# A change to a kernel

A Trainium2 kernel in raw Bass. Each change is traced through the code before it is run; then its result is given, and at the end why.

## The inputs

From the reference program:

~~~python
kernel_name = 'mk_gnn_resnorm_d4_gnn_r8_2c6a7d'
~~~

The reference program's inputs, by name, type and shape:

~~~text
x: float32 [12500, 32]
src: int32 [400000]
dst: int32 [400000]
edge_attr_2: float32 [400000, 2]
edge_attr_3: float32 [400000, 3]
edge_attr_5: float32 [400000, 5]
edge_weight: float32 [400000]
edge_weight1: float32 [400000, 1]
L0_gnn_W: float32 [6, 8, 8]
L1_gnn_weight: float32 [4, 4, 32, 32]
L2_gnn_g: float32 [32, 96]
L2_gnn_mu: float32 [3, 2]
L2_gnn_sigma: float32 [3, 2]
L2_gnn_root: float32 [32, 32]
L2_gnn_bias: float32 [32]
L3_gnn_w1: float32 [1, 64]
L3_gnn_b1: float32 [64]
L3_gnn_w2: float32 [64, 384]
L3_gnn_b2: float32 [384]
~~~

## The kernel

This version passes the check below. Parts that the changes do not touch are left out, as marked.

~~~python
import concourse.bass as bass
from concourse import mybir
from contextlib import ExitStack
import math
F32 = mybir.dt.float32
I32 = mybir.dt.int32
U32 = mybir.dt.uint32
BF16 = mybir.dt.bfloat16
ALU = mybir.AluOpType
ACT = mybir.ActivationFunctionType
AX = mybir.AxisListType
N, E = 12500, 400000
P = 128
TP = E // P
NP, NJ = 125, 100
T = 25
# ... lines 17 to 22 left out
QA = 0.3162277638912201
QB = 0.18257418274879456
QC = 0.3651483654975891
# ... lines 26 to 37 left out
def nth4(i, k):
    return i + 1 + k // 4
# ... lines 40 to 44 left out
    def up(self, by=1):
        self.n += by
        return self.h
    def now(self):
        return self.n
def gnn_kernel(nc, x, src, dst, ea2, ea3, ea5, ew, ew1, W0, W1, G2, MU, SG, ROOT, BIAS, w1, b1, w2, b2, out):
    ctx = ExitStack()
    with ctx:
        ctx.enter_context(nc.allow_non_contiguous_dma(reason="small strided loads of weights and block heads"))
        def sb(name, shape, dt=F32):
            return ctx.enter_context(nc.sbuf_tensor("s_" + name, shape, dt))
# ... lines 56 to 58 left out
        def sem(name):
            if name not in sems:
                sems[name] = ctx.enter_context(nc.semaphore("m_" + name))
            return sems[name]
# ... lines 63 to 84 left out
        io125 = sb("io125", [P, 125])
# ... lines 86 to 119 left out
        psall = ctx.enter_context(nc.psum_tensor("psall", [P, 4096], F32))
        ps = [psall[:, 512 * i:512 * i + 512] for i in range(8)]
        dv = Count(sem("dv"))
# ... lines 123 to 139 left out
        bj = lambda a: a[0:NP, :].unsqueeze(2).to_broadcast([NP, NJ, 32])
        CB = NB // P
        cv = Carve()
        dsti, dstf, q2 = cv(TP, I32), cv(TP), cv(TP)
        cv = Carve(17900)
# ... lines 145 to 154 left out
        for layer in (0, 2):
            cv = Carve(15400 if layer == 0 else 0)
            S = 512 if layer == 0 else 384
            tb[layer] = (cv(128), [cv(S) for _ in range(4)], [cv(NP) for _ in range(2)])
        cv = Carve(10350)
# ... lines 160 to 164 left out
        assert cv.at <= 15400
        TOP = ARENA - 9400
        ct = Carve(TOP)
        hi, lo = ct(TP), ct(TP)
        O = [ct(320).bitcast(BF16).rearrange("p (s b) -> p s b", s=5)[:, :, 0:125] for _ in range(5)]
        tm = ct(640).rearrange("p (s b) -> p s b", s=5)[:, :, 0:125]
        trib, ntrib, oneb = (ct(64).bitcast(BF16) for _ in range(3))
        zr = ct(640)
        h5 = hi.rearrange("p (t s) -> p s t", s=5)
        iop = ps[7][:, 256:381]
        iob = iop.unsqueeze(1).to_broadcast([P, 5, 125])
        R5s = psall[:, 0:640].rearrange("p (s b) -> p s b", s=5)[:, :, 0:125]
        swa, spos = dsti.bitcast(F32), q2
        swi = lo.bitcast(I32)
        cv = Carve()
        kc = cv(Q1)
        hb_ = cv(625)
        tot, tls, cum, bst = cv(125), cv(125), cv(125), cv(125)
        tid_i, tid = cv(27, I32), cv(27)
# ... lines 184 to 187 left out
        assert cv.at <= TOP
        hv = hb_.rearrange("p (s b) -> p s b", s=5)
        cv = Carve()
# ... lines 191 to 194 left out
        S1.at = [cv(2 * T) for _ in range(4)]
        S1.si = [cv(32 * (T + 1)) for _ in range(2)]
        S1.so = [cv(32 * (T + 1)) for _ in range(2)]
        S1.siv = [a.rearrange("p (f t) -> p f t", f=32) for a in S1.si]
        S1.sov = [a.rearrange("p (f t) -> p f t", f=32) for a in S1.so]
# ... lines 200 to 208 left out
        assert cv.at <= TOP
        S1.tv = ps[7][:, 0:4 * T]
        S1.cen = ps[7][:, 200:204]
        S1.mr = psall[:, 2048:2048 + 32 * (T + 1)]
        S1.mrv = S1.mr.rearrange("p (f t) -> p f t", f=32)
        QUADS = [(4 * g, 4) for g in range(6)] + [(24, 1)]
        cv = Carve()
# ... lines 216 to 225 left out
        assert cv.at <= ARENA
        class Layer:
            pass
        def part(a, o, n, t=T):
            return a[:, o:o + t * n].rearrange("p (t c) -> p t c", t=t)
        cv = Carve()
        L0 = Layer()
        L0.CW = 128
        L0.gb = [cv(T * 128) for _ in range(3)]
        L0.idx = [cv(T, U32) for _ in range(3)]
        L0.at = [cv(T * 9) for _ in range(3)]
        L0.si = [cv(32 * (T + 1)) for _ in range(2)]
        L0.so = [cv(32 * (T + 1)) for _ in range(2)]
# ... lines 239 to 251 stand in the diff
        cv = Carve()
        L2 = Layer()
        TB = T * B2
        L2.CW = 96
        L2.gb = [cv(T * 96) for _ in range(B2)]
# ... lines 257 to 260 left out
        L2.siv = L2.si.rearrange("p (f t) -> p f t", f=32)
        L2.sit = L2.siv[:, :, 1:T + 1].rearrange("p f t -> p t f")
        L2.dirs, L2.at, L2.YS = cv(TB * 3), cv(TB * 2), cv(TB * 9)
        L2.DF, L2.GS, L2.SQ, L2.n2 = part(cv(TB * 6), 0, 6, TB), part(cv(TB * 3), 0, 3, TB), part(cv(TB * 3), 0, 3, TB), part(cv(TB), 0, 1, TB)
        L2.half, L2.rs, L2.sx, L2.rxy = part(cv(TB), 0, 1, TB), part(cv(TB), 0, 1, TB), part(cv(TB), 0, 1, TB), part(cv(TB * 2), 0, 2, TB)
        L2.fa, L2.fb = part(cv(TB * 2), 0, 2, TB), part(cv(TB * 2), 0, 2, TB)
        L2.so = [cv(32 * (T + 1)) for _ in range(B2)]
        L2.sov = [a.rearrange("p (f t) -> p f t", f=32) for a in L2.so]
        L2.GSP = part(ps[6], 0, 3, TB)
        mr = [psall[:, 1024 * a:1024 * a + 32 * (T + 1)] for a in (1, 2)]
        mrv = [a.rearrange("p (f t) -> p f t", f=32) for a in mr]
        last_so = {0: L0.sov[0], 2: L2.sov[B2 - 1]}
        cv = Carve()
# ... lines 274 to 278 left out
        L3.ds = [cv(P * T) for _ in range(2)]
# ... lines 280 to 297 left out
        L3.rot = psall[:, 2760:2760 + T * 24]
        L3.vs = ps[6][:, 288:480]
        frp = [ps[7][:, 225 * a:225 * a + 225].rearrange("p (t c j) -> p t c j", t=T, c=3) for a in range(2)]
# ... lines 301 to 304 left out
        def after(e):
            e.wait_ge(dv.h, dv.now())
# ... lines 307 to 337 left out
        def vector_heads(e):
# ... lines 339 to 342 left out
            e.tensor_copy(io125[:, :], io_i).then_inc(dv.up(), 1)
# ... lines 344 to 347 left out
            e.tensor_tensor(ohh, hhi.unsqueeze(2).to_broadcast([P, CB, 125]), io125[:, :].unsqueeze(1).to_broadcast([P, CB, 125]), ALU.is_equal).then_inc(dv.up(), 1)
            e.tensor_tensor(ohl, hlo.unsqueeze(2).to_broadcast([P, CB, NJ]), io125[:, 0:NJ].unsqueeze(1).to_broadcast([P, CB, NJ]), ALU.is_equal).then_inc(dv.up(), 1)
            mk["heads"] = dv.n
            e.wait_ge(sem("pe_setup"), 1)
            e.tensor_copy(hh[0:NP], ps[6][0:NP, 256:256 + NJ]).then_inc(dv.up(), 1)
# ... lines 353 to 356 left out
            e.tensor_copy(pidf[0:NP, :], ps[6][0:NP, 400:401]).then_inc(dv.up(), 1)
# ... lines 358 to 365 left out
        def vector_between(e):
# ... lines 367 to 388 left out
            e.tensor_tensor(mask[:, 1:TP], dstf[:, 1:TP], dstf[:, 0:TP - 1], ALU.is_equal).then_inc(dv.up(), 1)
            vector_search(e, 24, 29)
            e.tensor_scalar(q2, dstf, dstf[:, 0:1], None, ALU.is_equal).then_inc(dv.up(), 1)
# ... lines 392 to 402 left out
            at = [37]
# ... lines 404 to 413 left out
        def vector_ends(e):
# ... lines 415 to 436 left out
            e.tensor_scalar(bcf[0:NP], cnt[0:NP, :], 0.0, float(2 * E), ALU.is_equal, ALU.mult).then_inc(dv.up(), 1)
# ... lines 438 to 442 left out
            e.tensor_scalar(junk[0:NP, 0:NJ], cnt[0:NP, :], 0.0, None, ALU.is_equal).then_inc(dv.up(), 1)
# ... lines 444 to 462 left out
            ka, kq = N1 * C3 * Y0, N1 * QC * Y2B
# ... lines 464 to 468 left out
                e.scalar_tensor_tensor(out=wr[:, b_, :, 1], in0=w11[:, :, :, 2], scalar=f, in1=w11[:, :, :, 0], op0=ALU.mult, op1=ALU.add).then_inc(dv.up(), 1)
                after(e)
                e.tensor_scalar(wr[:, b_, :, 1], wr[:, b_, :, 1], ka, None, ALU.mult).then_inc(dv.up(), 1)
        def vector_runs(e):
            e.wait_ge(sem("pe_setup"), 3)
            e.tensor_scalar(mfix[:, :], ps[6][:, 128:256], dlast, None, ALU.is_equal).then_inc(dv.up(), 1)
            after(e)
            e.tensor_tensor(mfix[:, :], mfix[:, :], tri[:, :], ALU.mult).then_inc(dv.up(), 1)
        def onehot(e, n, sl):
            return e.tensor_tensor(O[sl], h5[:, :, bass.ds(n, 1)].to_broadcast([P, 5, 125]), iob, ALU.is_equal)
        def vector_starts(e):
            e.tensor_copy(hb_.rearrange("p (s b) -> p s b", s=5), R5s).then_inc(dv.up(), 1)
            after(e)
            e.tensor_reduce(tot, hv.rearrange("p s b -> p b s"), AX.X, ALU.add).then_inc(dv.up(), 1)
            after(e)
            e.tensor_scalar(tot, tot, 127.0, None, ALU.add).then_inc(dv.up(), 1)
            after(e)
            e.tensor_copy(tli, tot).then_inc(dv.up(), 1)
# ... lines 487 to 507 left out
            for b in range(0, 125, 25):
                after(e)
                e.tensor_tensor(
                    big.rearrange("p (t b) -> p t b", t=27), cum[0:NP, b:b + 25].unsqueeze(1).to_broadcast([NP, 27, 25]),
                    tid[0:NP].unsqueeze(2).to_broadcast([NP, 27, 25]), ALU.is_le).then_inc(dv.up(), 1)
# ... lines 513 to 521 left out
            e.tensor_scalar(lst[0:NP, 0:1], ps[6][0:NP, 0:1], -1.0, None, ALU.add).then_inc(dv.up(), 1)
            e.tensor_scalar(lst[0:NP, 1:2], ps[6][0:NP, 1:2], 0.0, float(5 * E), ALU.is_equal, ALU.mult).then_inc(dv.up(), 1)
            e.tensor_scalar(gof[0:NP, 3:4], ps[6][0:NP, 1:2], -1.0, ps[6][0:NP, 0:1], ALU.mult, ALU.add).then_inc(dv.up(), 1)
# ... lines 525 to 538 left out
            e.tensor_scalar(var[0:NP, 0:32], io125[0:NP, 0:32], float(Q1), lst[0:NP, 0:1], ALU.mult, ALU.add).then_inc(dv.up(), 1)
# ... lines 540 to 542 left out
            e.tensor_tensor(xr[:, 1:Q1], kc[:, 1:Q1], kc[:, 0:Q1 - 1], ALU.is_equal).then_inc(dv.up(), 1)
# ... lines 544 to 548 left out
        def vector_chunk1(e, c, i, k):
            s4, s2 = k % 4, k % 2
            n0 = dv.n
            def up(ins, name=None):
                ins.then_inc(dv.up(), 1)
                if name:
                    ST[name] = dv.n - n0
            def prev():
                e.wait_ge(dv.h, c * PER1 + (mk["base1"] + dv.n - n0))
            so_ = S1.sov[s2][:, :, 1:T + 1].rearrange("p f t -> p t f")
            xb = S1.xb.rearrange("p (t b f) -> p t b f", t=T, b=4)
            tv = S1.tv.rearrange("p (t b) -> p t b", t=T)
            tu = S1.tu.rearrange("p (t a) -> p t a", t=T)
            pq, pi, pa, ai = S1.pq, S1.pi, S1.pa, S1.adr[s4].bitcast(I32)
            pay = S1.pay[s4].rearrange("p (t c) -> p t c", c=33)
            def outer(t0, t1, name):
                up(e.tensor_tensor(xb[:, t0:t1], so_[:, t0:t1].unsqueeze(2).to_broadcast([P, t1 - t0, 4, 32]),
                                   tv[:, t0:t1].unsqueeze(3).to_broadcast([P, t1 - t0, 4, 32]), ALU.mult), name)
            def row(q):
                e.wait_ge(sem("rk"), c * 10 + (2 * q + 2))
                up(onehot(e, c * 5 + q, q), f"oh{q}")
            def rank(q):
                e.wait_ge(sem("rk"), c * 10 + (2 * q + 11))
                prev()
                up(e.tensor_tensor(tm, O[q], R5s, ALU.mult), f"tm{q}")
                prev()
                up(e.tensor_reduce(pq[:, 5 * q:5 * q + 5].unsqueeze(2), tm, AX.X, ALU.add))
            def mix(g):
                t0, n = QUADS[g]
                yb = (k + g) % 2
                y = ps[2 + yb][:, 0:128 * n].rearrange("p (t o a) -> p t o a", t=n, a=4)
                w = S1.yw[yb][:, 0:128 * n]
                e.wait_ge(sem("p1_y"), c * 7 + (g + 3))
                up(e.tensor_tensor(w.rearrange("p (t o a) -> p t o a", t=n, a=4), y,
                                   tu[:, t0:t0 + n].unsqueeze(2).to_broadcast([P, n, 32, 4]), ALU.mult), f"mx{g}")
                prev()
                up(e.tensor_reduce(pay[:, t0:t0 + n, 0:32], w.rearrange("p (t o a) -> p t o a", t=n, a=4), AX.X, ALU.add))
            e.wait_ge(sem(f"at1_{s4}"), nth4(0 if i is None else i, k) * 16)
            e.wait_ge(sem("p1_b"), c * 2 + 2)
            up(e.tensor_tensor(S1.tent.rearrange("p (q m) -> p q m", m=4), S1.at[s4].unsqueeze(2).to_broadcast([P, 2 * T, 4]),
                               S1.cen.unsqueeze(1).to_broadcast([P, 2 * T, 4]), ALU.subtract), "tent")
            up(e.tensor_copy(S1.siv[s2][:, :, 0:1], S1.sov[1 - s2][:, :, T:T + 1]))
# ... lines 591 to 603 left out
            e.wait_ge(sem(f"sc{s4}"), (0 if i is None else i * 400) + (416 if k == 4 else 16))
# ... lines 605 to 622 left out
            up(e.tensor_copy(pq, pi))
            prev()
            up(e.scalar_tensor_tensor(out=pa, in0=pq, scalar=float(NT1), in1=pa, op0=ALU.mult, op1=ALU.add))
            prev()
            up(e.tensor_copy(S1.adr[s4], pa), "adr")
            assert dv.n - n0 == PER1, dv.n - n0
        def vector_spread(e):
            e.memset(S1.mrv[:, :, 0:1], 0.0).then_inc(dv.up(), 1)
            e.tensor_copy(S1.cen, cst[:, 0:4]).then_inc(dv.up(), 1)
            for a in range(2):
                e.memset(S1.so[a], 0.0).then_inc(dv.up(), 1)
            barrier(e, "vector")
            mk["base1"] = dv.n
            vector_chunk1(e, 0, None, 0)
            with e.Fori(0, 31) as i:
                for k in range(1, 5):
# ... lines 639 to 647 left out
        def vector_rows2(e, c, i, k, b):
# ... lines 649 to 651 left out
            e.tensor_tensor(F1.OHv[b], numbers2(k, b).to_broadcast([P, 4, 5, NJ]),
                            iop[:, 0:NJ].unsqueeze(1).unsqueeze(1).to_broadcast([P, 4, 5, NJ]), ALU.is_equal).then_inc(dv.up(), 1)
        def vector_sums2(e, c, i, k, b):
# ... lines 655 to 659 left out
            for j in range(5):
# ... lines 661 to 663 left out
                e.scalar_tensor_tensor(out=F1.row[s2][:, NJ * t:NJ * t + NJ], in0=so_far, scalar=F1.ms[s2][:, t:t + 1],
                                       in1=ps[(k + b) % 4][:, NJ * j:NJ * j + NJ], op0=ALU.mult, op1=ALU.add).then_inc(dv.up(), 1)
        def vector_chunk2(e, c, i, k):
            i_ = 0 if i is None else i
            vector_rows2(e, c, i_, k, 0)
            if i is None:
# ... lines 670 to 695 left out
        def vector_root(e, b):
# ... lines 697 to 699 left out
            e.tensor_tensor(to, fr, biasg[0:NP, :].unsqueeze(1).to_broadcast([NP, nj, 32]), ALU.add).then_inc(dv.up(), 1)
        def vector_table2(e, b):
            j0, nj = PARTS[b]
            after(e)
            for n in range(j0, j0 + nj):
                xrv = xr[0:NP, 32 * n:32 * n + 32]
# ... lines 706 to 713 stand in the diff
            e.wait_ge(dv.h, v0(c, "S"))
# ... lines 715 to 764 stand in the diff
            e.wait_ge(dv.h, v0(c, "g"))
            e.tensor_reduce(S[:, :, 8:32], w7.rearrange("p m t c -> p t c m"), AX.X, ALU.add)
            e.tensor_reduce(S[:, :, 0:8], w4, AX.X, ALU.add).then_inc(dv.up(), 1)
        def vector_edges0(e):
            e.wait_ge(sem("t0_out"), NJ)
            for s in range(4):
                e.wait_ge(sem(f"t0_st{s}"), 16 * (7 if s == 0 else 6))
            e.tensor_copy(iop, io125[:, :]).then_inc(dv.up(), 1)
# ... lines 773 to 778 stand in the diff
            with e.Fori(0, 31) as i:
                for k in range(1, 5):
                    vector_chunk0(e, i * 4 + k, i, k)
            dv.n = mk["base0"] + 125 * PER0
            vector_scan0(e, 124, 0).then_inc(dv.up(), 1)
# ... lines 784 to 789 left out
        def vector_frames(e, i, ph, step):
            Y = L2.YS.rearrange("p (t c j) -> p t c j", t=TB, c=3)
            a3 = L2.dirs.rearrange("p (t d) -> p t d", d=3)
            a2 = L2.at.rearrange("p (t d) -> p t d", d=2)
# ... lines 794 to 797 left out
            if ph == 0:
# ... lines 799 to 801 left out
                return e.tensor_tensor(DV, bm2(a2, 3), mug[:, :].rearrange("p (k d) -> p k d", k=3).unsqueeze(1).to_broadcast([P, TB, 3, 2]), ALU.subtract)
# ... lines 803 to 805 left out
            if ph == 2:
                return e.tensor_tensor(DF, DF, sgg[:, :].unsqueeze(1).to_broadcast([P, TB, 6]), ALU.mult)
# ... lines 808 to 894 left out
        def vector_chunk3(e, c, i, k, first=False, last=False):
# ... lines 896 to 904 left out
            def mul(g):
# ... lines 906 to 911 left out
                if g in ONPE:
                    m = 3 * ONPE.index(g)
                    e.tensor_tensor(
                        L3.prodA[:, m:m + 3], Rg[:, :, 0:256].rearrange("p t (v b) -> p t v b", v=16),
                        L3.G[s2][:, t0:t0 + n].unsqueeze(3).to_broadcast([P, n, 16, 16]), ALU.mult).then_inc(dv.up(), 1)
                    e.tensor_tensor(
                        L3.prodE[:, 2 * m:2 * m + 6], Rg[:, :, 256:384].unsqueeze(2).to_broadcast([P, n, 2, 128]),
                        L3.GE[s2][:, t0:t0 + n].rearrange("p t a v -> p (t a) v").unsqueeze(3).to_broadcast([P, 2 * n, 16, 8]), ALU.mult).then_inc(dv.up(), 1)
# ... lines 920 to 923 left out
                e.tensor_tensor(
                    pr[:, :, 0:256].rearrange("p t (b v) -> p t b v", v=16), Rg[:, :, 0:256].rearrange("p t (b v) -> p t b v", v=16),
                    L3.G[s2][:, t0:t0 + n].unsqueeze(2).to_broadcast([P, n, 16, 16]), ALU.mult).then_inc(dv.up(), 1)
                e.tensor_tensor(
                    pr[:, :, 256:512], Rg[:, :, 256:384].unsqueeze(2).to_broadcast([P, n, 2, 128]),
                    L3.GE[s2][:, t0:t0 + n].rearrange("p t a v -> p (t a) v").unsqueeze(2).to_broadcast([P, 2 * n, 8, 16]), ALU.mult).then_inc(dv.up(), 1)
# ... lines 930 to 936 left out
            def along(j):
# ... lines 938 to 940 left out
                if j == 0:
                    e.wait_ge(sem(f"g3_{(k + 1) % 4}"), nth4(i, k + 1) * 400)
# ... lines 943 to 1057 left out
        def vector_norm(e, layer, b):
            j0, nj = PARTS[b]
            X, A, Q = (a[0:NP, 32 * j0:32 * (j0 + nj)] for a in (xs, agg, ta))
# ... lines 1061 to 1125 left out
        def scalar_table(e, layer):
            _, st, xT = tb[layer]
            w = 128 if layer == 0 else 96
            def turned(g):
# ... lines 1130 to 1133 left out
                e.activation(xT[s], ps[6 + s][:, 0:NP], ACT.Copy).then_inc(sem(f"t{layer}_xT"), 1)
            turned(0)
            for g in range(25):
# ... lines 1137 to 1140 left out
                for q in range(4):
# ... lines 1142 to 1145 left out
                    e.activation(st[g % 4][0:NP, w * q:w * q + w], ps[n % 6][0:NP, 0:w], ACT.Copy).then_inc(sem(f"t{layer}_out"), 1)
        def scalar_chunk1(e, c, i, k):
            i_ = 0 if i is None else i
            s4, s2 = k % 4, k % 2
            e.wait_ge(sem(f"sc{s4}"), (0 if i is None else i * 400) + (416 if k == 4 else 16))
            e.activation(S1.pay[s4].rearrange("p (t c) -> p t c", c=33)[:, :, 32:33], lo[:, bass.ds(c * T, T)].unsqueeze(2), ACT.Copy).then_inc(sem("p1_lo"), 1)
            e.wait_ge(sem(f"inj1_{s4}"), nth4(i_, k) * 16)
# ... lines 1153 to 1158 left out
            e.activation(S1.mrv[:, :, 1:T + 1], mask[:, bass.ds(c * T, T)].unsqueeze(1).to_broadcast([P, 32, T]), ACT.Copy).then_inc(sem("p1_si"), 1)
# ... lines 1160 to 1163 left out
            for d, o_ in ((1, S1.tv), (0, S1.tu)):
                e.activation(o_.rearrange("p (t m) -> p t m", t=T), te[:, :, d], ACT.Relu, scale=-1.0 / H3C, bias=ones[:, 0:1]).then_inc(sem("p1_b"), 1)
            for g, (t0, n) in enumerate(QUADS):
# ... lines 1167 to 1169 left out
                e.activation(S1.xT[xb][:, 0:128 * n], ps[6][:, 0:128 * n], ACT.Copy).then_inc(sem("p1_x"), 1)
        def scalar_spread(e):
# ... lines 1172 to 1175 left out
            e.activation(S1.wt.rearrange("p (o a) -> p o a", a=4), S1.wl.rearrange("p (a o) -> p o a", a=4), ACT.Copy).then_inc(sem("p1_w"), 1)
# ... lines 1177 to 1181 left out
        def scalar_chunk2(e, c, i, k):
            s2 = k % 2
            e.wait_ge(dv.h, v2_sum(c - 2, 4))
            e.activation(F1.ms[s2], xr[:, bass.ds(c * T, T)], ACT.Copy).then_inc(sem("q_m"), 1)
            e.wait_ge(sem(f"ro1_{s2}"), nth2(0 if i is None else i, k) * 16)
            for b in (3,) if k % 2 else (2, 3):
# ... lines 1188 to 1193 left out
                e.activation(F1.OH[b], F1.OH[b], ACT.Relu, scale=-1.0, bias=ones[:, 0:1]).then_inc(sem("q_a"), 1 + k % 2)
# ... lines 1195 to 1212 left out
        def scalar_hidden3(e, i, k, c):
# ... lines 1214 to 1216 left out
            e.activation(L3.HS[s2][0:64], L3.ds[s2][0:64], ACT.Relu, scale=w1c[:, 0:1], bias=w1c[:, 1:2]).then_inc(sem("ac_h"), 1)
        def scalar_frames3(e, i, k):
            s2 = k % 2
            e.wait_ge(sem(f"fr3_{s2}"), nth2(i, k) * 16)
            e.activation(ps[7][:, 225 * s2:225 * s2 + 225], L3.fr[s2], ACT.Copy).then_inc(sem("ac_M"), 1)
        def scalar_split3(e, c, k):
# ... lines 1223 to 1229 left out
            e.activation(GE[:, :, :, 8:16], gv[:, :, 1:3], ACT.Copy).then_inc(sem("ac_G"), 1)
# ... lines 1231 to 1235 left out
        def scalar_vectors3(e, c, k):
            e.wait_ge(sem("pe_b"), c + 2)
            e.activation(L3.sit[(k - 1) % 2][:, :, 8:32], L3.rot.rearrange("p (t f) -> p t f", t=T), ACT.Copy).then_inc(sem("ac_B"), 1)
        def scalar_sums3(e, c, k):
# ... lines 1240 to 1242 left out
            e.activation(to[:, :, 0:3, 16:32], L3.vs[:, 96:192].rearrange("p (a t c) -> p a t c", a=2, t=3), ACT.Copy).then_inc(sem("ac_V"), 1)
        def scalar_row3(e, c, i, k):
# ... lines 1245 to 1247 left out
            e.activation(L3.row[p2].rearrange("p (t f) -> p t f", t=T), L3.so[p2][:, :, 1:T + 1].rearrange("p f t -> p t f"), ACT.Copy).then_inc(sem("rowc3"), 1)
            e.wait_ge(sem("rowc3"), c + 2)
            at = (c - 1) * (T * 32)
            e.dma_start(scan_d.rearrange("(p t) f -> p (t f)", p=P)[:, at:at + T * 32] if isinstance(c, int) else
                        scan_d.rearrange("(p t) f -> p (t f)", p=P)[:, bass.ds(at, T * 32)], L3.row[p2]).then_inc(sem(f"rowd3_{p2}"), 16)
        def scalar_chunk3(e, c, i, k, first=False, last=False):
            if not first:
                scalar_part3(e, c, k)
            e.activation(L3.mr[k % 2][:, :, 1:T + 1], mask[:, bass.ds(c * T, T)].unsqueeze(1).to_broadcast([P, 32, T]), ACT.Copy)
# ... lines 1257 to 1290 left out
        def scalar_mask(e, c, a, layer):
            e.activation(mrv[a][:, :, 1:T + 1], mask[:, bass.ds(c * T, T)].unsqueeze(1).to_broadcast([P, 32, T]), ACT.Copy).then_inc(sem(f"am{layer}"), 1)
        def scalar_row0(e, c, i, k, s2):
            e.wait_ge(dv.h, v0(c, "ready"))
            e.wait_ge(sem(f"rowd0_{s2}"), nth2(i, k) * 16)
            e.activation(L0.row[s2].rearrange("p (t f) -> p t f", t=T), L0.sov[s2][:, :, 1:T + 1].rearrange("p f t -> p t f"), ACT.Copy).then_inc(sem("rowc0"), 1)
            e.wait_ge(sem("rowc0"), c + 1)
# ... lines 1298 to 1313 stand in the diff
            e.wait_ge(sem("rowd0_0"), 16 * (63 + 1))
            e.wait_ge(sem("rowd0_1"), 16 * (62 + 1))
        def scalar_chunk2l(e, i, k, last):
            c = i * B2 + k
            e.wait_ge(dv.h, vl2(i, k, 0))
# ... lines 1319 to 1322 left out
            if not last and k == 4:
                e.wait_ge(dv.h, vl2(i, 4, 1))
                e.activation(L2.GSP, L2.GS, ACT.Exp, scale=-0.5).then_inc(sem("ac_gs"), 1)
            e.wait_ge(dv.h, vl2(i, k, 3))
            e.wait_ge(sem(f"rowd2_{k}"), i * 16 + 16)
            e.activation(L2.row[k].rearrange("p (t f) -> p t f", t=T), L2.sov[k][:, :, 1:T + 1].rearrange("p f t -> p t f"), ACT.Copy).then_inc(sem("rowc2"), 1)
            e.wait_ge(sem("rowc2"), c + (B2 + 1))
            at = c * (T * 32)
            e.dma_start(scan_d.rearrange("(p t) f -> p (t f)", p=P)[:, at:at + T * 32] if isinstance(at, int) else
                        scan_d.rearrange("(p t) f -> p (t f)", p=P)[:, bass.ds(at, T * 32)], L2.row[k]).then_inc(sem(f"rowd2_{k}"), 16)
        def scalar_edges2(e):
# ... lines 1334 to 1340 left out
            e.activation(L2.GSP, L2.GS, ACT.Exp, scale=-0.5).then_inc(sem("ac_gs"), 1)
# ... lines 1342 to 1352 left out
        def scalar_ends_of(e, layer):
# ... lines 1354 to 1356 left out
            for b, (j0, nj) in enumerate(PARTS):
                if layer != 1 or b < 2:
                    scalar_root(e, layer, b)
                if layer == 2:
                    e.wait_ge(dv.h, mk[2, "xs", b])
                    fr, to = (a[0:NP, 32 * j0:32 * (j0 + nj)].rearrange("p (n f) -> p n f", f=32) for a in (xs, xr))
                    e.activation(to[:, :, 0:8], fr[:, :, 0:8], ACT.Copy)
                    e.activation(to[:, :, 8:32].rearrange("p n (j v) -> p n j v", j=3), fr[:, :, 8:32].rearrange("p n (v j) -> p n j v", j=3), ACT.Copy).then_inc(sem("t3_in"), 1)
# ... lines 1365 to 1382 left out
        def tensor_heads(e):
# ... lines 1384 to 1388 left out
            e.matmul(ps[6][0:NP, 400:401], tri[0:NP, 0:NP], hcum[0:NP, NJ - 1:NJ], start=True, stop=True).then_inc(sem("pe_setup"), 1)
        def tensor_runs(e):
            e.wait_ge(dv.h, mk["dg"])
            e.matmul(ps[6][:, 128:256], ones[:, :], dg, start=True, stop=True).then_inc(sem("pe_setup"), 1)
        def tensor_table(e, layer):
# ... lines 1394 to 1398 left out
            for g in range(25):
                s = g % 2
                for h in ((0, 1) if g == 0 else (g + 1,)):
                    if h > 1:
                        e.wait_ge(sem(f"t{layer}_xT"), h - 1)
                    if h < 25:
                        if layer == 2:
                            e.wait_ge(dv.h, mk[1, "xs", min(h // 6, 3)])
                        e.transpose(ps[6 + h % 2][:, 0:NP], xs[0:NP, 128 * h:128 * h + 128], ident[0:NP, 0:NP]).then_inc(sem(f"t{layer}_tr"), 1)
                e.wait_ge(sem(f"t{layer}_xT"), g + 1)
                for q in range(4):
# ... lines 1410 to 1415 left out
                    e.matmul(ps[n % 6][0:NP, 0:128], xT[s][32 * q:32 * q + 32], wt[32 * q:32 * q + 32], start=True, stop=True).then_inc(sem(f"t{layer}_mm"), 1)
# ... lines 1417 to 1419 left out
        def tensor_starts(e):
# ... lines 1421 to 1423 left out
            e.matmul(ps[6][0:125, 0:1], cum[0:1, :], ones[0:1, 0:1], start=True, stop=True).then_inc(sem("pe_til"), 1)
            e.matmul(ps[6][0:125, 1:2], tls[0:1, :], ones[0:1, 0:1], start=True, stop=True).then_inc(sem("pe_til"), 1)
        def tensor_chunk1(e, c, k):
# ... lines 1427 to 1441 left out
            def before(q):
                e.wait_ge(dv.h, v1(c, f"oh{q}"))
                both(e, trib, O[q], False).then_inc(sem("rk"), 1)
            def behind(q):
                e.wait_ge(dv.h, v1(c, f"tm{q}"))
                both(e, ntrib, O[q], False).then_inc(sem("rk"), 1)
# ... lines 1448 to 1469 left out
        def tensor_chunk0(e, c):
            e.wait_ge(dv.h, v0(c, "oh"))
            for q in range(5):
                m = both(e, oneb, O[q], False)
            m.then_inc(sem("cnt_pe"), 1)
# ... lines 1475 to 1574 left out
            both(e, ones[0:1, :], zr[0:1].rearrange("p (a b) -> p a b", a=5)[:, :, 0:125], True).then_inc(sem("cnt_pe"), 1)
# ... lines 1576 to 1664 left out
        def gpsimd_chunk3(e, c, i, k):
# ... lines 1666 to 1670 left out
            for t in range(T):
                e.indirect_dma_start(
                    L3.gb[s][:, t], None, T3_d, bass.IndirectOffsetOnAxis(ap=L3.idx[s][:, t:t + 1], axis=0)).then_inc(sem(f"g3_{s}"), 16)
# ... lines 1674 to 1680 left out
        def gpsimd_chunk0(e, c, i, k):
            s = k % 4
            e.wait_ge(sem(f"ix_{s}"), nth4(0 if i is None else i, k) * 16)
            held(e)
            e.wait_ge(dv.h, v0(c - 4, "g"))
            held(e)
            for t in range(T):
                e.indirect_dma_start(
                    L0.gb[s][:, t * 128:(t + 1) * 128], None, T0_d,
                    bass.IndirectOffsetOnAxis(ap=L0.idx[s][:, t:t + 1], axis=0)).then_inc(sem(f"g_{s}"), 16)
# ... lines 1691 to 1698 left out
        def gpsimd_edges2(e):
            barrier(e, "gpsimd")
            with e.Fori(0, IT2) as i:
                for k in range(B2):
# ... lines 1703 to 1706 left out
                    for t in range(T):
                        e.indirect_dma_start(
                            L2.gb[k][:, t * 96:(t + 1) * 96], None, T2_d,
                            bass.IndirectOffsetOnAxis(ap=L2.idx[k][:, t:t + 1], axis=0)).then_inc(sem(f"g_{k}"), 16)
        def gpsimd_ends_of(e, layer):
# ... lines 1712 to 1714 left out
            if layer != 1:
                e.indirect_dma_start(frow[:, :], None, scan_d, bass.IndirectOffsetOnAxis(ap=fe[:, 0:1], axis=0)).then_inc(sem(f"frow{layer}"), 16)
                e.wait_ge(dv.h, mk[layer, "frow"])
                e.indirect_dma_start(scan_d, bass.IndirectOffsetOnAxis(ap=fe[:, 0:1], axis=0), frow[:, :], None).then_inc(sem(f"frow{layer}"), 16)
# ... lines 1719 to 1721 left out
            if layer == 1:
                for f in range(32):
                    e.indirect_dma_start(
                        agg[:, NJ * f:NJ * f + NJ], None, fold_d,
                        bass.IndirectOffsetOnAxis(ap=endb[:, f:f + 1], axis=0), bounds_check=P * Q1 - 1, oob_is_err=False).then_inc(sem("ng1"), 16)
                return
            for b, (j0, nj) in enumerate(PARTS):
                for j in range(j0, j0 + nj):
                    e.indirect_dma_start(
                        agg[:, 32 * j:32 * j + 32], None, scan_d,
                        bass.IndirectOffsetOnAxis(ap=endi[:, j:j + 1], axis=0), bounds_check=E - 1, oob_is_err=False).then_inc(sem(f"ng_{b}"), 16)
            if layer == 0:
                for b, (j0, nj) in enumerate(PARTS):
                    e.wait_ge(dv.h, mk[0, "xs", b])
                    if b == 2:
                        e.wait_ge(sem("st_x1"), 64)
                        e.indirect_dma_start(frow[:, :], None, X1_d, bass.IndirectOffsetOnAxis(ap=d0i[:, :].bitcast(U32), axis=0)).then_inc(sem("ld_d0"), 16)
                        for s in range(4):
                            e.indirect_dma_start(
                                S1.pay[s][:, 0:32], None, scan_d, bass.IndirectOffsetOnAxis(ap=fe[:, 0:1], axis=0)).then_inc(sem(f"sc{s}"), 16)
# ... lines 1742 to 1794 left out
        def sync_chunk1(e, c, k):
# ... lines 1796 to 1798 left out
            e.dma_start(S1.inj[s4], inj_d[0:E, :].rearrange("(p t) f -> p (t f)", p=P)[:, bass.ds(c * (32 * T), 32 * T)]).then_inc(sem(f"inj1_{s4}"), 16)
            e.wait_ge(dv.h, v1(c - 4, "tent"))
            e.sem_inc(idle2, 1)
            e.dma_start(S1.at[s4], ea2.rearrange("(p t) d -> p (t d)", p=P)[:, bass.ds(c * (2 * T), 2 * T)]).then_inc(sem(f"at1_{s4}"), 16)
# ... lines 1803 to 1808 left out
        def sync_chunk2(e, c, k):
# ... lines 1810 to 1812 left out
            e.dma_start(F1.rows[s2].rearrange("p (g w) -> p g w", g=4),
                        pay_d.rearrange("(p g q) c -> p g (q c)", p=P, g=4)[:, :, bass.ds(c * (33 * T), 33 * T)]).then_inc(sem(f"ro1_{s2}"), 16)
# ... lines 1815 to 1820 left out
        def sync_rows3(e, c, i, k):
# ... lines 1822 to 1824 left out
            e.dma_start(L3.idx[s].bitcast(I32), src_v[:, bass.ds(c * T, T)]).then_inc(sem(f"ix3_{s}"), 16)
        def sync_attr3(e, c, k):
            s = k % 2
            e.dma_start(L3.fr[s], Y_d[:, bass.ds(c * (T * 9), T * 9)]).then_inc(sem(f"fr3_{s}"), 16)
            e.dma_start(L3.ds[s][0:64], ew_d.rearrange("(o c) -> o c", o=1)[:, bass.ds(c * (P * T), P * T)].to_broadcast([64, P * T])).then_inc(sem(f"ds3_{s}"), 16)
        def sync_edges3(e):
            with e.Fori(0, 31) as i:
                for k in range(1, 5):
                    c = i * 4 + k
                    sync_rows3(e, c, i, k)
                    e.wait_ge(sem("ac_M"), c)
                    e.sem_inc(idle2, 1)
                    e.wait_ge(sem("ac_h"), c)
                    e.sem_inc(idle2, 1)
# ... lines 1839 to 1851 stand in the diff
                lo_, n = i * (106 * 33) + (14 + 27 * (k - 1) - (k == 4)) * 33, 26 + (k < 3)
            e.dma_start(pay_d.rearrange("(p t) c -> p (t c)", p=P)[:, bass.ds(lo_, 33 * n)], agg[:, 0:33 * n]).then_inc(sem("fill_p"), 16)
            e.dma_start(inj_d[0:E, :].rearrange("(p t) f -> p (t f)", p=P)[:, bass.ds(c * 800, 800)], agg[:, 924:1724]).then_inc(sem("fill_z"), 16)
        def sync_edges0(e):
            sync_chunk0(e, 0, None, 0)
# ... lines 1857 to 1862 stand in the diff
            e.dma_start(L2.at, ea2.rearrange("(p t) d -> p (t d)", p=P)[:, bass.ds(i * (TB * 2), TB * 2)]).then_inc(sem("at2"), 16)
            e.dma_start(L2.dirs, ea3.rearrange("(p t) d -> p (t d)", p=P)[:, bass.ds(i * (TB * 3), TB * 3)]).then_inc(sem("dr2"), 16)
        def sync_index2(e, i, k):
            e.dma_start(L2.idx[k].bitcast(I32), src_v[:, bass.ds(i * TB + k * T, T)]).then_inc(sem(f"ix_{k}"), 16)
        def sync_after2(e, i, k, n):
            e.wait_ge(dv.h, vl2(i, k, n))
            e.sem_inc(idle2, 1)
        def sync_edges2(e):
# ... lines 1871 to 1879 left out
            with e.Fori(0, IT2 - 2) as i:
                for k in range(B2):
# ... lines 1882 to 1885 left out
                    if k == 4:
                        e.dma_start(Y_d[:, bass.ds((i + 1) * (TB * 9), TB * 9)], L2.YS).then_inc(sem("yst"), 16)
# ... lines 1888 to 1963 left out
~~~

## The check

Each version is built for the chip and then run in the instruction-level simulator with its race detector on. The run must end, and the outputs must be finite and agree with the reference within bounds. A version can fail by a data race, a semaphore race, a deadlock, NaN or inf, wrong values, a read of memory that it has not written, or a refusal by the build. The simulator fills memory that was never written with NaN and refuses most reads of bytes that still belong to an earlier tile.

## Change 1, to the kernel above

~~~diff
--- before.py
+++ after.py
@@ -239,13 +239,15 @@
         L0.row = [cv(32 * T) for _ in range(2)]
         L0.work = cv(7 * T * 24 + T * 32)
         L0.bm = part(cv(T), 0, 1)
+        L0.q08 = part(cv(2 * T), 0, 2)
         assert cv.at <= 21400, cv.at
         cv = Carve(21400)
         L0.gb.append(cv(T * 128))
         L0.at.append(cv(T * 9))
         L0.idx.append(cv(T, U32))
         assert cv.at <= TOP, cv.at
-        L0.s1x, L0.sn, L0.Q, L0.a0 = part(ps[6], 0, 5), part(ps[6], 125, 3), part(ps[6], 200, 9), part(ps[6], 425, 1)
+        L0.s1x, L0.sn, L0.a0 = ([part(a, o, n) for a in (ps[6][:, 0:225], psall[:, 640:865])] for o, n in ((0, 5), (125, 3), (200, 1)))
+        L0.Q = [part(a, 0, 9) for a in (ps[6][:, 225:450], ps[7][:, 0:225])]
         L0.siv = [a.rearrange("p (f t) -> p f t", f=32) for a in L0.si]
         L0.sov = [a.rearrange("p (f t) -> p f t", f=32) for a in L0.so]
         L0.sit = [a[:, :, 1:T + 1].rearrange("p f t -> p t f") for a in L0.siv]
@@ -706,8 +708,8 @@
                 e.wait_ge(sem("t2_out"), n + 1)
                 e.tensor_tensor(xrv, xrv, ps[n % 6][0:NP, 96:128], ALU.add).then_inc(dv.up(), 1)
                 mk["t2", n] = dv.n
-        PER0 = 5
-        AT0 = {"ready": 1, "turned": 2, "oh": 3, "g": 4, "S": 5}
+        PER0 = 6
+        AT0 = {"ready": 1, "oh": 2, "bm": 3, "q8": 4, "g": 5, "S": 6}
         def v0(c, name):
             return c * PER0 + (mk["base0"] + AT0[name])
         def vector_scan0(e, c, s2):
@@ -715,50 +717,50 @@
             e.wait_ge(sem("am0"), c + 1)
             e.wait_ge(sem("rowc0"), c + 1)
             return e.tensor_tensor_scan(L0.so[s2], mr[s2], L0.si[s2], 0.0, ALU.mult, ALU.add)
+        def l0_in(s, o, w_):
+            return L0.at[s][:, o * T:(o + w_) * T].rearrange("p (t c) -> p t c", t=T)
+        def vector_middle0(e, s):
+            return e.tensor_scalar(L0.bm, l0_in(s, 4, 5)[:, :, 2:3], -QB, None, ALU.mult)
+        def vector_corners0(e, s):
+            a2 = l0_in(s, 4, 5)
+            e.scalar_tensor_tensor(out=L0.q08[:, :, 0:1], in0=a2[:, :, 4:5], scalar=-QA, in1=L0.bm, op0=ALU.mult, op1=ALU.add)
+            return e.scalar_tensor_tensor(out=L0.q08[:, :, 1:2], in0=a2[:, :, 4:5], scalar=QA, in1=L0.bm, op0=ALU.mult, op1=ALU.add)
         def vector_chunk0(e, c, i, k):
-            s, s2 = k % 4, k % 2
-            tv = lambda o, w_: L0.at[s][:, o * T:(o + w_) * T].rearrange("p (t c) -> p t c", t=T)
+            s, s2, sn_ = k % 4, k % 2, (k + 1) % 4
             g0 = L0.gb[s].rearrange("p (t c) -> p t c", t=T)
             S = L0.sit[s2]
-            a0, a1, a2 = L0.a0, L0.s1x[:, :, 0:3], tv(4, 5)
+            s1x, sn, Q, a0 = L0.s1x[s2], L0.sn[s2], L0.Q[s2], L0.a0[s2]
+            a1 = s1x[:, :, 0:3]
             w7 = L0.work[:, 0:7 * T * 24].rearrange("p (m t c) -> p m t c", m=7, t=T)
             w4 = L0.work[:, 7 * T * 24:].rearrange("p (t u m) -> p t u m", t=T, u=8)
-            s1x, sn, Q, bm = L0.s1x, L0.sn, L0.Q, L0.bm
             if i is not None:
-                vector_scan0(e, c - 1, 1 - s2)
-            e.wait_ge(sem(f"at0_{s}"), nth4(0 if i is None else i, k) * 48)
-            e.tensor_copy(a0, tv(0, 1))
-            e.tensor_copy(s1x[:, :, 0:3], tv(1, 3))
-            e.tensor_copy(s1x[:, :, 3:5], tv(1, 3)[:, :, 0:2]).then_inc(dv.up(), 1)
+                vector_scan0(e, c - 1, 1 - s2).then_inc(dv.up(), 1)
+            else:
+                e.tensor_copy(L0.siv[1][:, :, 0:1], L0.sov[0][:, :, T:T + 1]).then_inc(dv.up(), 1)
             e.wait_ge(sem("cnt_pe"), c + 1)
-            for q in range(3):
-                onehot(e, c * 5 + q, q)
-            e.wait_ge(dv.h, v0(c, "ready"))
-            e.tensor_copy(L0.siv[s2][:, :, 0:1], L0.sov[1 - s2][:, :, T:T + 1])
-            e.tensor_scalar(sn, s1x[:, :, 2:5], -1.0, None, ALU.mult)
-            for o0, st_, f in ((2, 4, 0), (1, 2, 1), (5, 2, 3)):
-                e.tensor_scalar(Q[:, :, o0:o0 + st_ + 1:st_], a2[:, :, f:f + 1].to_broadcast([P, T, 2]), QA, None, ALU.mult)
-            e.tensor_scalar(Q[:, :, 4:5], a2[:, :, 2:3], QC, None, ALU.mult)
-            e.tensor_scalar(bm, a2[:, :, 2:3], -QB, None, ALU.mult).then_inc(dv.up(), 1)
-            for q in range(3, 5):
-                onehot(e, c * 5 + q, q)
-            e.wait_ge(dv.h, v0(c, "turned"))
-            e.scalar_tensor_tensor(out=Q[:, :, 0:1], in0=a2[:, :, 4:5], scalar=-QA, in1=bm, op0=ALU.mult, op1=ALU.add)
-            e.scalar_tensor_tensor(out=Q[:, :, 8:9], in0=a2[:, :, 4:5], scalar=QA, in1=bm, op0=ALU.mult, op1=ALU.add).then_inc(dv.up(), 1)
+            for q in range(5):
+                m = onehot(e, c * 5 + q, q)
+            m.then_inc(dv.up(), 1)
+            e.wait_ge(sem(f"at0_{sn_}"), nth4(0 if i is None else i, k + 1) * 48)
+            vector_middle0(e, sn_).then_inc(dv.up(), 1)
             A2_ = g0[:, :, 8:16]
             A1_ = g0[:, :, 16:40]
             A3_ = g0[:, :, 40:64].rearrange("p t (u c) -> p t u c", c=3)
             A5_ = g0[:, :, 64:88].rearrange("p t (u c) -> p t u c", c=3)
             A4_ = g0[:, :, 88:128].rearrange("p t (u c) -> p t u c", c=5)
             wu = lambda n: w7[:, n].rearrange("p t (u c) -> p t u c", c=3)
+            e.wait_ge(dv.h, v0(c, "ready"))
+            e.wait_ge(sem("ac_q0"), c + 1)
             e.wait_ge(sem(f"g_{s}"), nth4(0 if i is None else i, k) * 400)
+            e.tensor_copy(L0.siv[s2][:, :, 0:1], L0.sov[1 - s2][:, :, T:T + 1])
             e.tensor_tensor(w7[:, 0], A1_, a0.to_broadcast([P, T, 24]), ALU.mult)
             e.tensor_tensor(wu(1), b3(A2_, 3), bm2(a1, 8), ALU.mult)
             e.tensor_tensor(wu(2), A4_[:, :, :, 2:5], bm2(s1x[:, :, 1:4], 8), ALU.mult)
             e.tensor_tensor(wu(3), A4_[:, :, :, 1:4], bm2(sn, 8), ALU.mult)
+            e.wait_ge(dv.h, v0(c, "bm"))
+            vector_corners0(e, sn_).then_inc(dv.up(), 1)
             e.tensor_tensor(w4[:, :, :, 0], g0[:, :, 0:8], a0.to_broadcast([P, T, 8]), ALU.mult)
             e.tensor_tensor(w4[:, :, :, 1:4], A3_, bm2(a1, 8), ALU.mult)
-            e.wait_ge(dv.h, v0(c, "oh"))
             for j in range(3):
                 m = e.tensor_tensor(wu(4 + j), A5_[:, :, :, j:j + 1].to_broadcast([P, T, 8, 3]), bm2(Q[:, :, 3 * j:3 * j + 3], 8), ALU.mult)
             m.then_inc(dv.up(), 1)
@@ -773,6 +775,10 @@
             for a in range(2):
                 e.memset(mrv[a][:, :, 0:1], 0.0).then_inc(dv.up(), 1)
                 e.memset(L0.so[a], 0.0).then_inc(dv.up(), 1)
+            e.wait_ge(sem("at0_0"), 48)
+            vector_middle0(e, 0).then_inc(dv.up(), 1)
+            after(e)
+            vector_corners0(e, 0).then_inc(dv.up(), 1)
             after(e)
             mk["base0"] = dv.n
             vector_chunk0(e, 0, None, 0)
@@ -1298,16 +1304,36 @@
             at = (c - 1) * (T * 32)
             e.dma_start(scan_d.rearrange("(p t) f -> p (t f)", p=P)[:, at:at + T * 32] if isinstance(c, int) else
                         scan_d.rearrange("(p t) f -> p (t f)", p=P)[:, bass.ds(at, T * 32)], L0.row[s2]).then_inc(sem(f"rowd0_{s2}"), 16)
+        def scalar_coef0(e, c, i, k):
+            s, b = k % 4, k % 2
+            a1, a2 = l0_in(s, 1, 3), l0_in(s, 4, 5)
+            s1x, sn, Q = L0.s1x[b], L0.sn[b], L0.Q[b]
+            e.wait_ge(sem(f"at0_{s}"), nth4(0 if i is None else i, k) * 48)
+            if i is not None:
+                e.wait_ge(dv.h, v0(c - 2, "g"))
+            e.activation(L0.a0[b], l0_in(s, 0, 1), ACT.Copy)
+            e.activation(s1x[:, :, 0:3], a1, ACT.Copy)
+            e.activation(s1x[:, :, 3:5], a1[:, :, 0:2], ACT.Copy)
+            e.activation(sn[:, :, 0:1], a1[:, :, 2:3], ACT.Copy, scale=-1.0)
+            e.activation(sn[:, :, 1:3], a1[:, :, 0:2], ACT.Copy, scale=-1.0)
+            for o0, st_, f in ((2, 4, 0), (1, 2, 1), (5, 2, 3)):
+                e.activation(Q[:, :, o0:o0 + st_ + 1:st_], a2[:, :, f:f + 1].to_broadcast([P, T, 2]), ACT.Copy, scale=QA)
+            e.activation(Q[:, :, 4:5], a2[:, :, 2:3], ACT.Copy, scale=QC)
+            if i is not None:
+                e.wait_ge(dv.h, v0(c - 1, "q8"))
+            e.activation(Q[:, :, 0:9:8], L0.q08, ACT.Copy).then_inc(sem("ac_q0"), 1)
         def scalar_edges0(e):
             e.sem_inc(sem("rowc0"), 1)
             for a in range(2):
                 e.sem_inc(sem(f"rowd0_{a}"), 16)
             e.wait_ge(dv.h, mk["base0"])
             scalar_mask(e, 0, 0, 0)
+            scalar_coef0(e, 0, None, 0)
             with e.Fori(0, 31) as i:
                 for k in range(1, 5):
                     c = i * 4 + k
                     scalar_mask(e, c, k % 2, 0)
+                    scalar_coef0(e, c, i, k)
                     scalar_row0(e, c, i, k - 1, 1 - k % 2)
             e.wait_ge(dv.h, mk["end0"])
             scalar_row0(e, 125, 31, 0, 0)
@@ -1839,13 +1865,15 @@
                     sync_attr3(e, c + 1, k + 1)
             e.wait_ge(sem("fr3_1"), 16 * 63)
             e.wait_ge(sem("ds3_1"), 16 * 63)
+        def sync_attr0(e, s, c):
+            for o, w_, a_ in ((0, 1, ew1), (1, 3, ea3), (4, 5, ea5)):
+                e.dma_start(L0.at[s][:, o * T:(o + w_) * T], a_.rearrange("(p t) d -> p (t d)", p=P)[:, bass.ds(c * (T * w_), T * w_)]).then_inc(sem(f"at0_{s}"), 16)
         def sync_chunk0(e, c, i, k):
             s = k % 4
             e.wait_ge(dv.h, v0(c - 4, "g"))
             e.sem_inc(idle2, 1)
             e.dma_start(L0.idx[s].bitcast(I32), src_v[:, bass.ds(c * T, T)]).then_inc(sem(f"ix_{s}"), 16)
-            for o, w_, a_ in ((0, 1, ew1), (1, 3, ea3), (4, 5, ea5)):
-                e.dma_start(L0.at[s][:, o * T:(o + w_) * T], a_.rearrange("(p t) d -> p (t d)", p=P)[:, bass.ds(c * (T * w_), T * w_)]).then_inc(sem(f"at0_{s}"), 16)
+            sync_attr0(e, s, c)
             if i is None:
                 lo_, n = 0, 14
             else:
@@ -1857,6 +1885,9 @@
             with e.Fori(0, 31) as i:
                 for k in range(1, 5):
                     sync_chunk0(e, i * 4 + k, i, k)
+            e.wait_ge(dv.h, v0(121, "g"))
+            sync_attr0(e, 1, 0)
+            e.wait_ge(sem("at0_1"), 32 * 48)
             e.wait_ge(sem("fill_p"), 125 * 16)
             e.wait_ge(sem("fill_z"), 125 * 16)
         def sync_attr2(e, i):
~~~

### Trace

1. The diff in order:
   - L0.q08: 50 words of SBUF. L0.s1x, sn, a0 become pairs: bank 6 columns 0:225 and psall 640:865 (bank 1). L0.Q becomes a pair: ps[6] 225:450 and ps[7] 0:225.
   - PER0 goes from 5 to 6, with a new AT0 map.
   - vector_chunk0 loses the coefficient copies, gains `vector_middle0` and `vector_corners0` for the next chunk, and gets waits on `ac_q0` and `at0_{sn_}`.
   - vector_edges0: a prologue for chunk 0, +2 on dv.
   - scalar_coef0 on ScalarE: ten writes to PSUM per chunk, and ac_q0 +1.
   - sync_attr0 factored out; one extra load into slot 1 after the loop.

2. Space. 9600 (gb) + 75 (idx) + 675 (at) + 1664 + 1664 (si, so) = 13678 words. `row` adds 1600 (15278), `work` 5000 (20278), bm 25, q08 50: 20353 words. The bound is 21400. It fits by 1047 words.

3. Operands. Each set is 125 + 75 + 25 = 225 columns, and Q is 225. Set 1 ends at 865, below mr at 1024, and starts at 640, just past R5s. ps[7] 0:225 is below iop at 256. The new ScalarE writes are fp32 with SBUF sources. DVE products still take one PSUM tensor each.

4. Values. Slices 2:7:4, 1:4:2, 5:8:2, then 4:5, then 0:9:8 cover Q elements {2,6}, {1,3}, {5,7}, 4, {0,8}: all nine, with the old scales QA, QC and the old corners. The old sn was minus s1x[2:5] = -(a1[2], a1[0], a1[1]); the new two writes give the same. ACTIVATE computes func(scale*in+bias), so Copy with scale is the product.

5. Counts. Per chunk: scan (or the chunk-0 copy) 1, last onehot 2, bm 3, corners 4, last product 5, final reduce 6. This agrees with AT0 and PER0. In chunk 0 the copy of so[0] into si[1] column 0 moves zeros and is rewritten by chunk 1.

6. Could `at0_{sn_}` be waited with a wrong number? Chunk 0 waits at0_1 >= 48: the first load. i=0, k=3 waits at0_0 >= 2*48: loads 0 and 4. i=15, k=4 (chunk 64) waits at0_1 >= 17*48: chunks 1,5,...,65 are 17 loads. The last, chunk 124, waits at0_1 >= 32*48, and chunks 1..121 give only 31. The extra `sync_attr0(e, 1, 0)` supplies the 32nd. It waits v0(121,"g"), which DVE reaches without it. Closed.

7. Is at[s] overwritten while read? The load of c waits v0(c-4,"g"). DVE passes that only after `ac_q0` >= c-3, that is after ScalarE finished coef(c-4); DVE's own reads of that slot were in chunk c-5. The extra load into slot 1 after g(121) has the same cover.

8. Prologue cycle? DVE waits at0_0 >= 48 before base0. With X the count before edges0's increments, base0 = X+7, and sync's chunk 0 waits base0-19 = X-12, already passed. Chunk 3 waits base0-1, reached after middle0, which needs slot 0 only. The old gate for chunk 0 was X+5-16 = X-11, so the early load moves by one increment; chunk 1 stays at X-6 and later ones move later. What stands at X-12 is left out, so that step of one cannot be tested further.

9. q08. DVE writes it in the prologue; ScalarE starts after base0. In chunk c DVE waits `ac_q0` >= c+1 before corners overwrite it, and ac_q0 is on the very activation that reads it. ScalarE for c waits v0(c-1,"q8"). Both directions are ordered. bm: `v0(c,"bm")` precedes the corners; the next middle0 comes after the waits on g and S, so after the old corners.

10. PSUM sets. coef(c) waits v0(c-2,"g"), the last reader of set c%2; DVE reads after ac_q0 >= c+1. For c=1 the wait is base0-1. ScalarE's queue is strict FIFO, and the one increment on the last write follows the other writes. Closed by bytes.

11. Engine cycle in the loop? ScalarE: mask(c), coef(c), row0(c). coef(c) needs q8(c-1); DVE reaches that with ready(c-1), ac_q0 of c-1, and the gather. DVE's scan(c-1) in chunk c needs rowc0 >= c, given by row0(c-1), issued before mask(c). row0(c) waits ready(c), now the scan's own increment. No ring; the tail scan(124) with row0(125) keeps its shape.

12. Carry. `tensor_copy(L0.siv[s2]...)` now follows the wait on ready, so it reads the finished scan(c-1). The next scan of that buffer waits S. Ordered.

13. Banks. R5s covers 0:637, so its fifth block is in bank 1, beside set 1. PE in chunk c starts after oh, while DVE reads set 1 for odd c, and while ScalarE may write set 1 for c+1. Bank 7: ScalarE writes Q[1] while DVE onehots read iop. No bytes overlap, but no line orders these pairs. The Trainium skill states that two engines on one bank and quadrant at once collide whatever the addresses. On the chip this is a genuine exposure. Does the check act on it without byte overlap? The passing kernel puts both halves of frp in bank 7, filled by ScalarE in alternation, and begins L3.rot at 2760 in the middle of bank 5, across into bank 6. That suggests byte-level tracking, but the waits around those are partly left out, so it is not proof. This stays open.

14. has_written: ScalarE writes do not touch the bits, and the counting matmuls address only R5s columns, so set 1 in bank 1 keeps its data.

15. Weighing. Bytes, counts, the last wait and the queues all close. The riskiest new access is set 1 of the coefficients: its bytes are closed by `v0(c - 2, "g")` and `ac_q0`, but its bank is shared with PE and with iop. The forecast is a pass, with a bank conflict as the main alternative.

Verdict before the run: it passes the check (chance of passing: 66 in 100).

### Result

The version failed with a data race.

~~~text
PsumBankConflict: PSUM bank conflict (core 0): Activation WRITE(psall) and the earlier PE WRITE(psall) both use PSUM bank 1, partitions 0-31, and nothing orders them: the earlier instruction is PE instruction #154 and engine Activation is only synchronized with PE instructions through #152.
Prior Instruction I-6983 :  PE Matmult out=[dt.float32@psall_set+512:[[4096, 128], [1, 125]]] in=[dt.float32@s_arena_set+34494:[[34700, 1], [1, 125]], dt.float32@s_ones_set:[[128, 1], [1, 128]]] start_tensor_calc=True stop_tensor_calc=True tile_size=(32, 128) tile_position=(0, 0)  update:S[m_cnt_pe]++1
Current Instruction I-4829 : ACT Activation wait:S[m_dv]>=R[Activation_tmp_4826] out=[dt.float32@psall_set+840:[[4096, 128], [1, 25]]] in=[dt.float32@s_arena_set+9900:[[34700, 128], [1, 25]], 0, 1, 0] func=ActivationFunctionType.Copy 
~~~

## Trying a fix

Step 13 of the trace found this fault. The write at `psall` 840 is `L0.a0[1]` (640 + 200), and the PE write at 512 is the fifth `R5s` block, both in bank 1. The same slip is `L0.Q[1]` beside `iop` in bank 7.

~~~diff
--- before.py
+++ after.py
@@ -241,4 +241,5 @@
         L0.bm = part(cv(T), 0, 1)
         L0.q08 = part(cv(2 * T), 0, 2)
+        L0.odd = cv(450)
         assert cv.at <= 21400, cv.at
         cv = Carve(21400)
@@ -247,6 +248,6 @@
         L0.idx.append(cv(T, U32))
         assert cv.at <= TOP, cv.at
-        L0.s1x, L0.sn, L0.a0 = ([part(a, o, n) for a in (ps[6][:, 0:225], psall[:, 640:865])] for o, n in ((0, 5), (125, 3), (200, 1)))
-        L0.Q = [part(a, 0, 9) for a in (ps[6][:, 225:450], ps[7][:, 0:225])]
+        L0.s1x, L0.sn, L0.a0 = ([part(a, o, n) for a in (ps[6][:, 0:225], L0.odd[:, 0:225])] for o, n in ((0, 5), (125, 3), (200, 1)))
+        L0.Q = [part(a, 0, 9) for a in (ps[6][:, 225:450], L0.odd[:, 225:450])]
         L0.siv = [a.rearrange("p (f t) -> p f t", f=32) for a in L0.si]
         L0.sov = [a.rearrange("p (f t) -> p f t", f=32) for a in L0.so]
~~~

The odd set leaves PSUM, so ScalarE no longer touches bank 1 or bank 7 for it. The even set stays in bank 6, where `v0(c - 2, "g")` and `ac_q0` order both directions. SBUF use becomes 20353 + 450 = 20803 words, under 21400. The new risk is an earlier or later user of those words in left-out lines, or an untested ordering that the first fault hid, such as the load gate at X-12. Both seem less likely than a pass. Chance of passing: 80 in 100.

The patched version passed the check.

The run confirms that the odd set no longer meets an unordered engine in PSUM, and that words 20353 to 20802 are free enough for the check; the patched version was not run on a chip. The patch cures both bank clashes and keeps the double-buffered ScalarE coefficients. It gives up PSUM for the odd set, so products of odd chunks read two SBUF inputs. Free space there was a guess at left-out lines.

## Why change 1 failed

Two engines in one bank and quadrant need an order between them even where the columns are disjoint; the rule is in the message and in the Trainium skill's PSUM page.

The first pair is not one of step 13's per-chunk pairs. The PE instruction belongs to the opening `both(e, ones[0:1, :], zr..., True)`. The coefficients are those of chunk 1, where ScalarE has waited on DVE's count only up to base0: `mk["base0"]`, then `v0(c - 2, "g")` = base0 - 1. In this phase the printed DVE wait on `cnt_pe` comes after base0, so those waits carry nothing about that matmul.

Before the change DVE itself wrote the coefficients, all in bank 6, so in the layer-0 loop no ScalarE write met `R5s` or `iop`.

A chip could be harmed (not run): the skill page reports an error status and mostly dropped ScalarE writes when such accesses overlap in time. The counting matmuls of later even chunks were likewise unordered with the next coefficients.

The trace in hindsight. Step 13 reached the place and left it open, and step 15 still forecast a pass. It said "No bytes overlap, but no line orders these pairs", cited the bank rule, then let the layout of `frp` and `L3.rot` suggest "byte-level tracking". The step itself called this no proof, and the support was weak: `frp` is filled by one engine, and neither layout shows two unordered engines in a bank.

Step 13 named the per-chunk counts but not the opening zero matmul. Step 10 did work out base0 - 1 for c = 1, but "Closed by bytes" tested only the set's own readers.

The second exposure in step 13, Q[1] beside `iop` in bank 7, is a likely conflict too: the coefficients of odd c wait for "g" of c - 2, while the onehots of c - 1 read `iop`. The run stopped before it could show this pair, and the patched version no longer has it. The deciding counts hold, including X - 12 in step 8 and 32 loads in step 6. The total of 20353 words in step 2 left room for the odd set in SBUF.

To carry over. When a change makes an engine read or write a PSUM bank that another engine also uses in the same 32-partition quadrant, list every access to that bank and quadrant, reads and the opening matmul included. Find what orders each pair of accesses from two different engines, even where the columns are disjoint.
